# A change to a kernel

A Trainium2 kernel in raw Bass. Each change is traced through the code before it is run; then its result is given, and at the end why.

## The inputs

From the reference program:

~~~python
kernel_name = 'mk_adaln_ffn_d4_seqx_r8_c55d27'
~~~

The reference program's inputs, by name, type and shape:

~~~text
x: float32 [64, 32, 512]
itok_B_3_7: int32 [64]
itok_B_2_6: int32 [64]
itok_Bx16_0_63: int32 [64, 16]
itok_B_207_1644: int32 [64]
itok_B_0_30: int32 [64]
L0_cond_weight: float32 [8, 512, 512]
L0_ffn_gate_w: float32 [512, 8]
L0_ffn_up_w: float32 [512, 1024]
L0_ffn_down_w: float32 [1024, 512]
L0_ffn_fc1_w: float32 [512, 256]
L0_ffn_fc2_w: float32 [256, 512]
L0_ffn_expert_w: float32 [256, 256]
L0_ffn_ln_gamma: float32 [512]
L0_ffn_ln_beta: float32 [512]
L1_cond_W_gate: float32 [1376, 512]
L1_cond_W_up: float32 [1376, 512]
L1_cond_W_down: float32 [512, 1376]
L1_cond_A_gate: float32 [1, 16, 16, 512]
L1_cond_B_gate: float32 [1, 16, 1376, 16]
L1_cond_A_up: float32 [1, 16, 16, 512]
L1_cond_B_up: float32 [1, 16, 1376, 16]
L1_cond_A_down: float32 [1, 16, 16, 1376]
L1_cond_B_down: float32 [1, 16, 512, 16]
L1_ffn_W_base: float32 [512, 512]
L1_ffn_b_base: float32 [512]
L1_ffn_W_gate: float32 [8, 512]
L1_ffn_W_thr: float32 [1, 512]
L1_ffn_b_thr: float32 [1]
L1_ffn_A: float32 [8, 16, 512]
L1_ffn_B: float32 [8, 512, 16]
L2_cond_Wq: float32 [4096, 512]
L2_cond_Wk: float32 [1024, 512]
L2_cond_Wv: float32 [1024, 512]
L2_cond_Wo: float32 [512, 4096]
L2_cond_q_norm_w: float32 [128]
L2_cond_k_norm_w: float32 [128]
L2_cond_k_cache: float32 [64, 32, 8, 128]
L2_cond_v_cache: float32 [64, 32, 8, 128]
L2_ffn_W_base: float32 [512, 512]
L2_ffn_b_base: float32 [512]
L2_ffn_W_router: float32 [8, 512]
L2_ffn_A: float32 [8, 16, 512]
L2_ffn_B: float32 [8, 512, 16]
L3_cond_weights: float32 [32, 32, 32]
L3_ffn_W: float32 [512, 512]
L3_ffn_bias: float32 [512]
L3_ffn_A: float32 [16, 16, 512]
L3_ffn_Bf: float32 [16, 512, 16]
L3_ffn_coeffs: float32 [16]
L3_ffn_scales: float32 [16]
~~~

## The kernel

This version passes the check below. Parts that the changes do not touch are left out, as marked.

~~~python
from contextlib import ExitStack
import numpy as np
import concourse.bass as bass
from concourse import mybir
F32 = mybir.dt.float32
F32R = mybir.dt.float32r
I32 = mybir.dt.int32
U32 = mybir.dt.uint32
ALU = mybir.AluOpType
ACT = mybir.ActivationFunctionType
AX = mybir.AxisListType.X
P = 128
NT = 16
NB = 64
D = 512
FT = 11
SCALE = 1.0 / float(np.sqrt(128))
S_ = slice(None)
class Stage:
    def __init__(self, nc, name):
        self.nc, self.name = nc, name
        self.mem, self.marks = ExitStack(), ExitStack()
        self.sems = []
    def sb(self, name, shape, dt=F32):
        return self.mem.enter_context(self.nc.sbuf_tensor(f"{self.name}_{name}", shape, dt))
    def ps(self, name, shape):
        return self.mem.enter_context(self.nc.psum_tensor(f"{self.name}_{name}", shape, F32))
    def pair(self, name, shape):
        return self.sb(name + "H", shape, F32R), self.sb(name + "L", shape, F32R)
    def sem(self, name):
# ... lines 31 to 47 stand in the diff
    def sem(self, k):
        return self.sems[k % self.n]
    def at(self, k, part=None):
        return 16 * (self.each * (k // self.n) + (part or self.each))
    def landed(self, k, part=None):
        return self.sem(k), self.at(k, part)
class Chain:
    def __init__(self, sem):
        self.sem, self.n = sem, 0
# ... lines 57 to 61 left out
class Weights:
    def __init__(self, st, n, cols, tiles, name="stage"):
        self.tiles = tiles
        self.raw = st.slots(name, n, [P, cols])
        self.hi, self.lo_v, self.lo_g = st.sem(name + "_hi"), st.sem(name + "_lov"), st.sem(name + "_log")
# ... lines 67 to 69 left out
    def view(self, k):
        h = self.tiles[k][0]
        kn, n = h.shape[1], h.shape[2]
# ... lines 73 to 84 left out
    def fetch(self, sp, k):
        if k >= self.raw.n:
            self.ready(sp, k - self.raw.n)
        sp.dma_start(self.view(k), self.tiles[k][2]).then_inc(self.raw.sem(k), 16)
    def high(self, act, k):
        act.wait_ge(self.raw.sem(k), self.raw.at(k))
        act.activation(self.tiles[k][0], self.view(k), ACT.Copy).then_inc(self.hi, 1)
    def low(self, e, k):
        h, l, _ = self.tiles[k]
        e.wait_ge(self.hi, k + 1)
        e.tensor_tensor(l, self.view(k), h.bitcast(F32), ALU.subtract).then_inc(self.lo_g if self.by_pool(k) else self.lo_v, 1)
class Front:
    def __init__(self, st, src, ident, ahead, dst, sems=None):
        self.src, self.ident, self.dst = src, ident, dst
        self.nat = st.slots("nat", ahead, [P, D], sems=sems)
        self.ps = [st.ps(f"frontp{i}", [P, 4, P]) for i in range(2)]
        self.turned, self.hi, self.lo = st.sem("turned"), st.sem("front_hi"), st.sem("front_lo")
    def fetch(self, sp, t):
        if t >= self.nat.n:
            sp.wait_ge(self.turned, t - self.nat.n + 1)
        sp.dma_start(self.nat[t][:, :], self.src[t * P:(t + 1) * P, :]).then_inc(self.nat.sem(t), 16)
    def gather(self, pool, t, rows):
        if t >= self.nat.n:
            pool.wait_ge(self.turned, t - self.nat.n + 1)
        pool.indirect_dma_start(self.nat[t][:, :], None, self.src,
                                bass.IndirectOffsetOnAxis(ap=rows[:, t:t + 1], axis=0)).then_inc(self.nat.sem(t), 16)
# ... lines 111 to 117 left out
    def high(self, act, t):
        act.wait_ge(self.turned, t + 1)
        act.activation(self.dst(t)[0], self.ps[t % 2][:, :, :], ACT.Copy).then_inc(self.hi, 1)
    def low(self, dve, t):
        h, l = self.dst(t)
        dve.wait_ge(self.hi, t + 1)
        dve.tensor_tensor(l, self.ps[t % 2][:, :, :], h.bitcast(F32), ALU.subtract).then_inc(self.lo, 1)
def sl(pair, *at):
    return pair[0][at], pair[1][at]
def mm3(pe, out, ks, start=True, stop=True):
    n = 3 * len(ks)
    for m, ((ah, al), (bh, bl)) in enumerate(ks):
        for z, (a, b) in enumerate(((ah, bh), (ah, bl), (al, bh))):
            i = pe.matmul(out, a, b, start=start and m + z == 0, stop=stop and 3 * m + z == n - 1)
    return i
def low_part(e, pair, src):
    return e.tensor_tensor(pair[1], src, pair[0].bitcast(F32), ALU.subtract)
# ... lines 135 to 138 left out
def l0_cond(nc, A, S):
    st = Stage(nc, "l0c")
# ... lines 141 to 163 left out
    x_hi, x_lo, mm, copied = st.sem("x_hi"), st.sem("x_lo"), st.sem("mm"), st.sem("copied")
# ... lines 165 to 169 left out
    with nc.Block() as block:
# ... lines 171 to 190 left out
        def _(act):
            r = [act.alloc_register(f"actlane{m}") for m in range(8)]
            def high(s):
                if s >= NG:
                    return
                if s >= NX:
                    act.wait_ge(mm, s - NX + 1)
                if s % 2 == 0:
                    act.reg_load(r[0:min(8, NL - 4 * s)], src[0:1, 4 * s:min(4 * s + 8, NL)])
                for j in range(4):
                    v = act.snap(r[4 * (s % 2) + j], min_val=0, max_val=NB - 1)
                    act.activation(lane(xm[s % NX][0], j), xs[:, :, bass.ds(v * 32, 32)], ACT.Copy).then_inc(x_hi, 1)
# ... lines 203 to 221 left out
            def low(s):
                if s >= NG:
                    return
                if s % 2 == 0:
                    dve.reg_load(r[0:min(8, NL - 4 * s)], src[0:1, 4 * s:min(4 * s + 8, NL)])
                for j in range(4):
                    v = dve.snap(r[4 * (s % 2) + j], min_val=0, max_val=NB - 1)
                    h, l = (lane(z, j) for z in xm[s % NX])
                    dve.wait_ge(x_hi, 4 * s + j + 1)
                    dve.tensor_tensor(l, xs[:, :, bass.ds(v * 32, 32)], h.bitcast(F32), ALU.subtract).then_inc(x_lo, 1)
# ... lines 232 to 273 left out
        def _(pe):
# ... lines 275 to 285 left out
            def group(s, k, passes, first=False, last=False):
                at = own[s % 8] + k * 8 * D
# ... lines 288 to 316 left out
def l0_ffn(nc, A, S, before):
    st = Stage(nc, "l0f")
# ... lines 319 to 329 left out
    half = st.sb("eps", [P, 2])
# ... lines 331 to 370 left out
    def bank(cb, i):
        return pw[(24 * cb + i) % 6]
# ... lines 373 to 567 left out
def l1_up(nc, A, S, before):
    st = Stage(nc, "l1u")
    ident, _ = S["ident"]
    C, NC = 256, 8
# ... lines 572 to 578 left out
    xT = [st.pair(f"xT{i}", [P, 4, C]) for i in range(2)]
# ... lines 580 to 593 left out
    before_x = S["x1_stores"]
# ... lines 595 to 602 left out
    def bank(*key):
        return pw[use[key] % 6][:, 0:C]
    def bank_free(pe, *key):
        u = use[key] - 6
        if u >= 0:
            kind, c, i = used[u]
# ... lines 609 to 791 left out
def l1_down(nc, A, S, before):
    st = Stage(nc, "l1d")
    C = 256
# ... lines 795 to 821 left out
    def bank(cb, i):
        return pw[(6 * cb + i) % 8]
# ... lines 824 to 830 left out
    with nc.Block() as block:
# ... lines 832 to 834 left out
            def fetch(cb, ks):
                for k in ks:
                    i = FT * cb + k
                    if i >= 4:
                        a_ready(sp, i - 4)
                    sp.dma_start(raw[i][:, :], S["act"][k * P:(k + 1) * P, cb * D:(cb + 1) * D]).then_inc(raw.sem(i), 16)
# ... lines 841 to 875 left out
            def low(cb, ks):
                for k in ks:
                    if k % 2:
                        i = FT * cb + k
                        pool.wait_ge(a_hi, i + 1)
                        low_part(pool, sl(ap[i % NA], S_, S_), raw[i][:, :]).then_inc(a_lo_g, 1)
# ... lines 882 to 890 left out
        def _(act):
            def high(cb, ks):
                for k in ks:
                    i = FT * cb + k
                    act.wait_ge(*raw.landed(i))
                    if i >= NA:
                        act.wait_ge(a_used, i - NA + 1)
                    act.activation(ap[i % NA][0][:, :], raw[i][:, :], ACT.Copy).then_inc(a_hi, 1)
# ... lines 899 to 925 left out
            def low(cb, ks):
                for k in ks:
                    if k % 2 == 0:
                        i = FT * cb + k
                        dve.wait_ge(a_hi, i + 1)
                        low_part(dve, sl(ap[i % NA], S_, S_), raw[i][:, :]).then_inc(a_lo_v, 1)
# ... lines 932 to 1010 left out
class Rope:
    def __init__(self, st, A, S):
        self.A = A
        self.posi, self.posi_in = st.const("posi", [P, NT], I32)
        self.pcol, self.pcol_in = st.const("pcol", [P, 1])
        self.invf, self.invf_in = st.const("invf", [P, 64])
        self.ws = {n: st.const(f"w{n}", [P, P]) for n in ("q", "k")}
        self.pos = st.sb("pos", [P, NT])
        self.fr, self.kk = st.sb("fr", [P, NT, 64]), st.sb("kk", [P, NT, 64])
        self.angle, self.sines, self.made_v, self.made_g = (st.sem(n) for n in ("angle", "sines", "rope_v", "rope_g"))
        self.tabs = S["rope"]
        S["rope_made"] = self.made_v, self.made_g
    def fetch(self, sp):
        sp.dma_start(self.posi[:, :], self.A["seqcol"]).then_inc(self.posi_in, 16)
        sp.dma_start(self.pcol[:, :], self.A["pcol"]).then_inc(self.pcol_in, 16)
        sp.dma_start(self.invf[:, :], self.A["invf"]).then_inc(self.invf_in, 16)
        for n in ("q", "k"):
            w, w_in = self.ws[n]
            sp.dma_start(w[:, :], row_bc(self.A[f"{n}norm"], P)).then_inc(w_in, 16)
    def weights(self, n, lo):
        half = slice(0, 64) if lo else slice(64, P)
        return self.ws[n][0][:, half].unsqueeze(1).broadcast_to([P, NT, 64])
    def on_vector(self, dve):
# ... lines 1034 to 1064 left out
        dve.tensor_scalar(kk, kk, -1.0, float(np.pi / 2), ALU.mult, ALU.add).then_inc(angle, 1)
# ... lines 1066 to 1081 left out
        if tt in (8, 9):
# ... lines 1083 to 1088 left out
class Blocks:
    def __init__(self, st, A, S):
        self.A = A
        self.bd = S["bd"]
        self.wg, self.wg_in = S["wg"]
        self.jm, self.jm_in = st.const("jm", [P, 4])
        self.wx = st.sb("wx", [P, NT, 4, 32])
        self.masked, self.hi, self.lo = st.sem("wx_masked"), st.sem("bd_hi"), st.sem("bd_lo")
        S["bd_made"] = self.lo
    def fetch(self, sp):
        sp.dma_start(self.jm[:, :], self.A["jmask"]).then_inc(self.jm_in, 16)
    def on_vector(self, dve):
        dve.wait_ge(self.wg_in, 16 * NB)
        dve.wait_ge(self.jm_in, 16)
        for m in range(4):
# ... lines 1104 to 1108 left out
            low_part(dve, sl(self.bd, S_, gs, S_, S_), self.wx[:, gs, :, :]).then_inc(self.lo, 1)
            yield
    def on_scalar(self, act, tt):
        if 2 <= tt < 6:
            m = tt - 2
            gs = slice(4 * m, 4 * m + 4)
            act.wait_ge(self.masked, 4 * m + 4)
            act.activation(self.bd[0][:, gs, :, :], self.wx[:, gs, :, :], ACT.Copy).then_inc(self.hi, 1)
    def on_pool(self, pool, tt):
        pass
def moe(nc, A, S, before, kind, Beside):
    st = Stage(nc, f"moe{kind}")
    beside = Beside(st, A, S)
# ... lines 1122 to 1131 stand in the diff
    po = [st.ps(f"po{i}", [P, D]) for i in range(2)]
    sm = [st.sb(f"sm{i}", [P, 64]) for i in range(4)]
# ... lines 1134 to 1136 left out
    xr = st.slots("xr", 6, [P, D], each=2)
    w = Weights(st, 2, 2048, [(*sl(gc, S_, S_, S_), rows_of(A[f"gc{kind}"], 0, 4)),
                              (*sl(base, S_, S_, S_), rows_of(A[f"base{kind}"], 0, 4)),
                              (*sl(bt, S_, S_, S_), A[f"bt{kind}"].unsqueeze(1))])
    bias, bias_in = st.const("bias", [P, D])
# ... lines 1142 to 1151 left out
    with nc.Block() as block:
        @block.sync
        def _(sp):
            def fetch(tt):
                if tt < NT:
                    if tt >= 6:
                        sp.wait_ge(d_lo, tt - 5)
                    sp.dma_start(dr[tt][:, :, :], rows_of(S["d"], 0, 4)[:, :, tt * P:(tt + 1) * P]).then_inc(dr.sem(tt), 16)
            def old(tt):
                if tt < NT:
                    if tt >= 6:
                        sp.wait_ge(*xr.landed(tt - 6, 2))
# ... lines 1164 to 1169 left out
            for k in range(first, end):
                sp.wait_ge(*before_d.landed(k))
# ... lines 1172 to 1175 left out
            sp.dma_start(bias[:, :], row_bc(A[f"b{kind}"], D)).then_inc(bias_in, 16)
# ... lines 1177 to 1188 left out
        def _(pool):
            w.low(pool, 2)
            pool.wait_ge(bias_in, 16)
            for tt in range(NT):
                pool.wait_ge(*xr.landed(tt, 1))
# ... lines 1194 to 1236 left out
        def _(dve):
# ... lines 1238 to 1295 left out
            def lora(tt):
                if tt < NT:
                    dve.wait_ge(h_hi, tt + 1)
                    low_part(dve, sl(hT[tt % 4], S_, S_), pt[tt % 2][:, 0:P]).then_inc(h_lo, 1)
# ... lines 1300 to 1323 left out
        def _(pe):
            def gates(tt):
                if tt < NT:
# ... lines 1327 to 1329 left out
                    mm3(pe, pl[tt % 4][:, 0:G + P], [(sl(dT[tt % 8], S_, k, S_), sl(gc, S_, k, S_)) for k in range(4)]).then_inc(gate_mm, 1)
# ... lines 1331 to 1341 left out
            for tt in range(NT):
# ... lines 1343 to 1347 left out
                mm3(pe, ps[:, :], [(sl(dT[tt % 8], S_, k, S_), sl(base, S_, k, S_)) for k in range(4)], stop=False)
                lora(tt + 1)
                pe.wait_ge(h_lo, tt + 1)
                mm3(pe, ps[:, :], [(sl(hT[tt % 4], S_, S_), sl(bt, S_, 0, S_))], start=False).then_inc(out_mm, 1)
# ... lines 1352 to 1354 left out
    S[dst + "_stores"] = xr
    return st
# ... lines 1357 to 1365 stand in the diff
    nat = st.slots("nat", 2, [P, D])
    tabs = S["rope"]
    made_v, made_g = S["rope_made"]
    qs = [st.sb(f"qs{i}", [P, 5, P]) for i in range(2)]
    vs = st.slots("vs", 2, [P, P])
# ... lines 1371 to 1374 left out
    qo = st.slots("qo", 2, [P, 4, 2, P], F32R)
    ko = st.slots("ko", 2, [P, 2, P], F32R)
    half_set, x_turned, x_hi, x_lo = (st.sem(n) for n in ("half_set", "x_turned", "x_hi", "x_lo"))
    qkv_mm, q_copied, v_copied, squared, turned_by = (st.sem(n) for n in ("qkv_mm", "q_copied", "v_copied", "squared", "rotated"))
    summed, varied, rooted, cosed, joined, scaled = (st.sem(n) for n in ("summed", "varied", "rooted", "cosed", "joined", "scaled"))
    turned, o_hi, o_lo = (st.sem(n) for n in ("turned", "o_hi", "o_lo"))
    st0, st0_in = S["stage"]
# ... lines 1382 to 1387 stand in the diff
        if n < NT - 2:
            use["x", n + 2] = len(use)
# ... lines 1390 to 1392 left out
    def bank(*key):
        return pt[use[key] % 2]
    with nc.Block() as block:
        @block.sync
        def _(sp):
# ... lines 1398 to 1402 left out
            def stores(n):
                hg, tt = steps[n]
                half, h4 = divmod(hg, 4)
                sp.wait_ge(o_lo, 2 * n + 1)
                sp.dma_start(S["qT"][half, 4 * tt:4 * tt + 4, :, h4, :].rearrange("b d x -> d b x"),
                             qo[n][:, :, :, :].rearrange("p b z x -> p b (z x)").bitcast(F32)).then_inc(qo.sem(n), 16)
# ... lines 1409 to 1416 stand in the diff
            x_tile(1)
            w.fetch(sp, 3)
# ... lines 1419 to 1426 stand in the diff
                    w.fetch(sp, 4 * hg + 4 + begin[tt])
                sp.wait_ge(v_copied, n + 1)
                sp.dma_start(S["vn"][tt * P:(tt + 1) * P, hg * P:(hg + 1) * P], vs[n][:, :]).then_inc(vs.sem(n), 16)
# ... lines 1430 to 1435 stand in the diff
        def _(pool):
            pool.memset(half[:, :], -0.5).then_inc(half_set, 1)
            w.low(pool, 2)
            pool.wait_ge(half_set, 1)
            pool.wait_ge(made_v, 4)
            lo, hi = slice(0, 64), slice(64, P)
            for n, (hg, tt) in enumerate(steps):
# ... lines 1443 to 1454 left out
                pool.tensor_tensor(f[:, 10:15], f[:, 5:10], half[:, :], ALU.pow).then_inc(rooted, 1)
        @block.scalar
        def _(act):
            def high(k):
                if k >= 8:
                    act.wait_ge(qkv_mm, NT * (k // 4 - 1))
                w.high(act, k)
# ... lines 1462 to 1468 stand in the diff
                act.wait_ge(rooted, n + 1)
                for h in range(5):
                    act.activation(o[:, h, :], o[:, h, :], ACT.Copy, scale=f[:, 10 + h:11 + h]).then_inc(scaled, 1)
            def turned_parts(n):
                ps = bank("q", n)
                act.wait_ge(turned, n + 1)
                if n >= 2:
                    act.wait_ge(*qo.landed(n - 2))
                act.activation(qo[n][:, :, 0, :].rearrange("p b (h s) -> p h b s", h=4),
                               ps[:, 0:4, :].rearrange("p h (b s) -> p h b s", b=4), ACT.Copy).then_inc(o_hi, 1)
                if n >= 2:
                    act.wait_ge(*ko.landed(n - 2))
                act.activation(ko[n][:, 0, :], ps[:, 4, :], ACT.Copy).then_inc(o_hi, 1)
# ... lines 1482 to 1485 left out
            for n, (hg, tt) in enumerate(steps):
# ... lines 1487 to 1491 left out
                act.wait_ge(qkv_mm, n + 1)
# ... lines 1493 to 1495 left out
                act.activation(q[:, :, :].rearrange("p h d -> p (h d)"), ps[:, 0:640], ACT.Copy).then_inc(q_copied, 1)
                if n >= 2:
                    act.wait_ge(*vs.landed(n - 2))
                act.activation(vs[n][:, :], ps[:, 640:768], ACT.Copy).then_inc(v_copied, 1)
# ... lines 1500 to 1502 left out
                act.activation(sq[n % 2][:, :, :], q[:, :, :], ACT.Square).then_inc(squared, 1)
                if n >= 1:
# ... lines 1505 to 1510 stand in the diff
        @block.vector
        def _(dve):
# ... lines 1513 to 1519 stand in the diff
                low_part(dve, [qo[n][:, :, z, :].rearrange("p b (h s) -> p h b s", h=4) for z in range(2)],
                         ps[:, 0:4, :].rearrange("p h (b s) -> p h b s", b=4)).then_inc(o_lo, 1)
                dve.wait_ge(o_hi, 2 * n + 2)
                low_part(dve, [ko[n][:, z, :] for z in range(2)], ps[:, 4, :]).then_inc(o_lo, 1)
# ... lines 1524 to 1529 left out
            for n, (hg, tt) in enumerate(steps):
# ... lines 1531 to 1545 left out
                dve.tensor_tensor(o[:, 4, :], q[:, 4, :], tabs["k"][0][:, tt, :], ALU.mult).then_inc(cosed, 1)
                dve.wait_ge(cosed, 2 * n + 2)
                dve.wait_ge(turned_by, 4 * n + 4)
# ... lines 1549 to 1554 stand in the diff
        def _(pe):
            def bank_free(*key):
                u = use[key] - 2
                if u >= 0:
                    kind, i = used[u]
                    if kind == "x":
                        pe.wait_ge(x_lo, i + 1)
                    else:
                        pe.wait_ge(o_lo, 2 * i + 2)
            def tokens(t):
                if t < NT:
                    pe.wait_ge(*nat.landed(t))
                    bank_free("x", t)
                    for k in range(4):
                        i = pe.transpose(bank("x", t)[:, k, :], nat[t][:, k * P:(k + 1) * P], ident[:, :])
                    i.then_inc(x_turned, 1)
            def turn(n):
                pe.wait_ge(scaled, 5 * n + 5)
                bank_free("q", n)
                for h in range(5):
                    i = pe.transpose(bank("q", n)[:, h, :], qn[n % 3][:, h, :], ident[:, :])
                i.then_inc(turned, 1)
# ... lines 1577 to 1583 stand in the diff
                if tt == 0:
                    w.ready_to(pe, 4 * hg + 3)
# ... lines 1586 to 1592 stand in the diff
            turn(N - 2)
# ... lines 1594 to 1600 stand in the diff
    KV = 17 * 32
    G = 2 * NB
    U = G * 4
# ... lines 1604 to 1611 stand in the diff
    iota, iota_in = st.const("iota", [P, KV])
# ... lines 1613 to 1622 stand in the diff
    ps_s = [st.ps(f"s{i}", [P, 1024]) for i in range(2)]
    ps_t = [st.ps(f"t{i}", [P, 4, P]) for i in range(2)]
# ... lines 1625 to 1631 left out
    chunk_hi, chunk_v, chunk_g = (st.sem(n) for n in ("chunk_hi", "chunk_v", "chunk_g"))
    pages_v, pages_g, keyed, masked, cleared = (st.sem(n) for n in ("pages_v", "pages_g", "keyed", "masked", "cleared"))
    score_mm, maxed, negated, exped = (st.sem(n) for n in ("score_mm", "maxed", "negated", "exped"))
    inverted, scaled, newed = (st.sem(n) for n in ("inverted", "scaled", "newed"))
    turned, new_turned, t_copied, new_copied, pv_mm, o_copied = (
# ... lines 1637 to 1652 stand in the diff
        if g >= 2:
            e.wait_ge(score_mm, 4 * (g - 1))
        e.reg_load(r[0:len(js)], tab[0:1, b * 16 + js[0]:b * 16 + js[0] + len(js)])
        for m, j in enumerate(js):
            v = e.snap(r[m], min_val=0, max_val=63)
            e.tensor_copy(K[:, j:j + 1, :, :].rearrange("p a z n -> p a (z n)"),
                          Kall[:, bass.ds(v, 1), :, :].rearrange("p a z n -> p a (z n)")).then_inc(mark, 1)
    def chunk_tiles(n):
        half, m = divmod(n, 4)
        return [Kall[:, 16 * m:16 * m + 16, z, :] for z in range(2)]
# ... lines 1663 to 1665 left out
    with nc.Block() as block:
        @block.sync
        def _(sp):
# ... lines 1669 to 1675 stand in the diff
                half, b = divmod(g, NB)
# ... lines 1677 to 1684 stand in the diff
            def fetch_new_values(g):
                half, b = divmod(g, NB)
# ... lines 1687 to 1690 left out
                for h in range(4):
                    sp.dma_start(Nr[g][32 * h:32 * h + 32, h, :],
                                 S["vn"][b * 32:(b + 1) * 32, (4 * half + h) * P:(4 * half + h + 1) * P]).then_inc(Nr.sem(g), 16)
# ... lines 1694 to 1709 stand in the diff
                    half, b = divmod(pv // 4, NB)
                    k = pv // 8
                    sp.wait_ge(o_copied, pv + 1)
                    sp.dma_start(S["ao"][16 * half:16 * half + 16, :, b // 2 * 64:(b // 2 + 1) * 64].rearrange("h d t -> d h t"),
                                 ao[k][:, :, :, :].rearrange("p g h t -> p (g h) t")).then_inc(ao.sem(k), 16)
                if sc is not None:
                    g, hg = divmod(sc, 4)
                    if hg == 1:
# ... lines 1718 to 1723 stand in the diff
        @block.gpsimd
# ... lines 1725 to 1740 stand in the diff
                if hg == 1:
                    if g >= 2:
                        pool.wait_ge(pv_mm, 4 * (g - 1))
                    pool.indirect_dma_start(Vr[g][:, :], None, A["v"],
                                            bass.IndirectOffsetOnAxis(ap=rows[:, half, b:b + 1], axis=0)).then_inc(Vr.sem(g), 16)
                n = g + 1
                if n < G and n != NB and hg == 0:
                    page_copies(pool, r, n, range(4, 16), pages_g)
                if change.get(sc) == 5:
                    low(5)
                if change.get(sc) == 7:
                    for m in range(4, 8):
                        chunk_done(pool, m)
                    page_copies(pool, r, n, range(10, 16), pages_g)
        @block.scalar
# ... lines 1756 to 1768 stand in the diff
                    act.wait_ge(turned, tr + 1)
                    if tr >= 2:
                        act.wait_ge(pv_mm, tr - 1)
                    act.activation(ptr[tr % 2][:, :, :], ps_t[tr % 2][:, :, :], ACT.Copy).then_inc(t_copied, 1)
                if pv is not None:
                    g, hg = divmod(pv, 4)
                    k = pv // 8
                    act.wait_ge(pv_mm, pv + 1)
                    if pv % 8 == 0 and k >= 2:
                        act.wait_ge(*ao.landed(k - 2))
                    act.activation(ao[k][:, hg, :, 32 * (g % 2):32 * (g % 2) + 32],
                                   ps_x[pv % 2][:, P:256].rearrange("p (h s) -> p h s", h=4), ACT.Copy).then_inc(o_copied, 1)
                if sc is not None:
# ... lines 1782 to 1787 left out
                    if sc in change:
                        high(change[sc])
        @block.vector
# ... lines 1791 to 1808 stand in the diff
            for h in range(2):
# ... lines 1810 to 1824 stand in the diff
                    g, hg = divmod(sc, 4)
                    s = str_[sc % 4]
# ... lines 1827 to 1869 left out
        def _(pe):
            for i in range(U + LV):
                sc, nm, tr, pv = units(i)
                if sc is not None:
                    g, hg = divmod(sc, 4)
                    Q, K, s = Qr[g], Kr[g % 2], ps_s[sc % 2]
                    c = slice(32 * hg, 32 * hg + 32)
                    if hg == 0:
                        pe.wait_ge(*Qr.landed(g))
                        pe.wait_ge(pages_v, copied_v(g))
                        pe.wait_ge(pages_g, copied_g(g))
                        pe.wait_ge(keyed, g + 1)
# ... lines 1882 to 1915 left out
def l2_out(nc, A, S, before):
    st = Stage(nc, "l2o")
# ... lines 1918 to 1925 left out
    N = len(steps)
# ... lines 1927 to 1929 left out
    with nc.Block() as block:
        @block.sync
        def _(sp):
            def fetch(n):
                if n < N:
                    cb, k = steps[n]
                    if n >= 6:
                        sp.wait_ge(a_lo, n - 5)
                    sp.dma_start(a[n][:, :], S["ao"][k, :, cb * D:(cb + 1) * D]).then_inc(a.sem(n), 16)
                    if weights_at(n) is not None:
                        w.fetch(sp, weights_at(n))
# ... lines 1941 to 1958 left out
        def _(act):
            def high(n):
                if n < N:
                    act.wait_ge(*a.landed(n))
                    if n >= 4:
                        act.wait_ge(out_mm, n - 3)
                    act.activation(parts[n % 4][0][:, :], a[n][:, :], ACT.Copy).then_inc(a_hi, 1)
# ... lines 1966 to 1985 left out
            def low(n):
                if n < N:
                    dve.wait_ge(a_hi, n + 1)
                    low_part(dve, sl(parts[n % 4], S_, S_), a[n][:, :]).then_inc(a_lo, 1)
# ... lines 1990 to 2017 left out
def l3(nc, A, S, before):
    st = Stage(nc, "l3")
    base = st.pair("base", [P, 4, D])
# ... lines 2021 to 2028 left out
    sc, sc_in = st.const("sc", [P, 2])
# ... lines 2030 to 2038 left out
    x_hi, x_lo, biased, c_mm, c_hi, c_lo, out_mm, added = (
        st.sem(n) for n in ("x_hi", "x_lo", "biased", "c_mm", "c_hi", "c_lo", "out_mm", "added"))
    b_scaled, b_hi, b_lo, a_hi, a_lo = (st.sem(n) for n in ("b_scaled", "b_hi", "b_lo", "a_hi", "a_lo"))
    fold_mm, folded, base_hi, base_lo = (st.sem(n) for n in ("fold_mm", "folded", "base_hi", "base_lo"))
    before_x = S["x3_stores"]
    with nc.Block() as block:
# ... lines 2045 to 2105 left out
        def _(dve):
# ... lines 2107 to 2131 left out
            for k in range(4):
                dve.wait_ge(base_hi, k + 1)
                low_part(dve, sl(base, S_, k, S_), whole[:, k, :]).then_inc(base_lo, 1)
# ... lines 2135 to 2144 left out
        def _(pe):
            def mixed(tt):
                if tt < NT:
                    pe.wait_ge(x_lo, tt + 1)
# ... lines 2149 to 2156 left out
            for k in range(4):
                if k >= 2:
                    pe.wait_ge(folded, k - 1)
                mm3(pe, pm[k % 2][:, :], [(sl(a3, S_, m, slice(k * P, (k + 1) * P)), sl(b3, S_, m, S_)) for m in range(2)]).then_inc(fold_mm, 1)
# ... lines 2161 to 2163 left out
            for tt in range(NT):
# ... lines 2165 to 2169 left out
                mm3(pe, po[tt % 3][:, :], [(sl(cT[tt % 3], S_, k, S_), sl(base, S_, k, S_)) for k in range(4)]).then_inc(out_mm, 1)
# ... lines 2171 to 2174 left out
def build(nc, A, out):
    def dram(name, shape, dt=F32):
        return nc.dram_tensor(name, shape, dt, kind="Internal").ap()
    S = {"y0": dram("s_y0", (P * (NB // 4 + 7), D))}
# ... lines 2179 to 2185 left out
    for n in ("x1", "x2", "x3"):
        S[n] = dram("s_" + n, (2048, D))
    outer = ExitStack()
    with outer:
        S["wg"] = (outer.enter_context(nc.sbuf_tensor("wg", [P, NT, 32], F32)), outer.enter_context(nc.semaphore("wgs")))
        S["gather_in"] = [outer.enter_context(nc.semaphore(f"gather_in{i}")) for i in range(4)]
        S["values_in"] = [outer.enter_context(nc.semaphore(f"values_in{i}")) for i in range(2)]
        S["lanes"] = outer.enter_context(nc.sbuf_tensor("lanes", [P, NT], I32))
        S["ident"] = (outer.enter_context(nc.sbuf_tensor("ident", [P, P], F32)), outer.enter_context(nc.semaphore("s_ident")))
        st = l0_cond(nc, A, S)
        st = l0_ffn(nc, A, S, st)
# ... lines 2197 to 2203 stand in the diff
            st = moe(nc, A, S, st, 1, Rope)
            st = l2_qkv(nc, A, S, st)
        st = l2_attn(nc, A, S, st)
        stage.close()
        st = l2_out(nc, A, S, st)
        with ExitStack() as mid:
            S["bd"] = tuple(mid.enter_context(nc.sbuf_tensor(f"bd{q}", [P, NT, 4, 32], F32R)) for q in "HL")
            st = moe(nc, A, S, st, 2, Blocks)
            l3(nc, A, S, st)
def kernel(**inputs):
# ... lines 2214 to 2246 left out
    wq = inputs["L2_cond_Wq"].reshape(8, 512, D)
# ... lines 2248 to 2274 left out
    A = {n: nc.dram_tensor("in_" + n, a.shape, mybir.dt.from_np(a.dtype), kind="ExternalInput").ap()
         for n, a in arrays.items()}
# ... lines 2277 to 2280 left out
~~~

## The check

Each version is built for the chip and then run in the instruction-level simulator with its race detector on. The run must end, and the outputs must be finite and agree with the reference within bounds. A version can fail by a data race, a semaphore race, a deadlock, NaN or inf, wrong values, a read of memory that it has not written, or a refusal by the build. The simulator fills memory that was never written with NaN and refuses most reads of bytes that still belong to an earlier tile. The race detector takes semaphore waits and drains, with what follows from them, as order. Queue order serves between TensorE's matmuls and transposes, except in the row-tile case below; on another engine it does not order a compute instruction's write after an earlier compute instruction's read, whatever the distance. It also counts as data races, when nothing orders them, two engines on one PSUM bank and 32-partition quadrant, reads included; two matmuls from different row tiles of one tiling mode into one bank and quadrant; and two Pool instructions in which different Q7 cores both read or both write the same 16 partitions, the cores being counted from each operand's start partition. A wait on an engine's compute instruction covers its earlier compute instructions. Most reads of SBUF or PSUM bytes last written under another tensor's name are refused, padding included.

## Change 1, to the kernel above

~~~diff
--- before.py
+++ after.py
@@ -31,17 +31,17 @@
         s = self.marks.enter_context(self.nc.semaphore(f"{self.name}_{name}"))
         self.sems.append(s)
         return s
-    def slots(self, name, n, shape, dt=F32, each=1, sems=None):
-        return Slots(self, name, n, shape, dt, each, sems)
+    def slots(self, name, n, shape, dt=F32, each=1, sems=None, bufs=None):
+        return Slots(self, name, n, shape, dt, each, sems, bufs)
     def const(self, name, shape, dt=F32):
         return self.sb(name, shape, dt), self.sem(name)
     def clear(self, sp):
         for s in self.sems:
             sp.sem_clear(s)
 class Slots:
-    def __init__(self, st, name, n, shape, dt, each, sems):
+    def __init__(self, st, name, n, shape, dt, each, sems, bufs):
         self.n, self.each = n, each
-        self.bufs = [st.sb(f"{name}{i}", shape, dt) for i in range(n)]
+        self.bufs = bufs or [st.sb(f"{name}{i}", shape, dt) for i in range(n)]
         self.sems = sems or [st.sem(f"{name}{i}") for i in range(n)]
     def __getitem__(self, k):
         return self.bufs[k % self.n]
@@ -1122,10 +1122,18 @@
     G = 10 if kind == 1 else 8
     src, dst = ("x1", "x2") if kind == 1 else ("x2", "x3")
     ident, _ = S["ident"]
-    base = st.pair("base", [P, 4, D])
-    gc = st.pair("gc", [P, 4, G + P])
-    bt = st.pair("bt", [P, 1, D])
-    dT = [st.pair(f"dT{i}", [P, 4, P]) for i in range(8)]
+    pair = st.pair
+    if kind == 1:
+        room = S["cache"][:, :, :, :].rearrange("p a z n -> p (a z n)")
+        taken = [0]
+        def pair(name, shape):
+            n = int(np.prod(shape[1:]))
+            at, taken[0] = taken[0], taken[0] + 2 * n
+            return tuple(room[:, at + z * n:at + z * n + n].rearrange("p (a n) -> p a n", a=shape[1]) for z in range(2))
+    base = pair("base", [P, 4, D])
+    gc = pair("gc", [P, 4, G + P])
+    bt = pair("bt", [P, 1, D])
+    dT = [pair(f"dT{i}", [P, 4, P]) for i in range(8)]
     dr = st.slots("dr", 6, [P, 4, P])
     pl = [st.ps(f"pl{i}", [P, D]) for i in range(4)]
     pt = [st.ps(f"pt{i}", [P, D]) for i in range(2)]
@@ -1357,9 +1365,14 @@
 def l2_qkv(nc, A, S, before):
     st = Stage(nc, "l2q")
     ident, _ = S["ident"]
-    xT = st.pair("xT", [P, 4, 2048])
-    wq = [st.pair(f"w{i}", [P, 4, 768]) for i in range(2)]
+    K0, (q0, q0_in), (kn0, kn0_in) = S["keys"], S["q0"], S["kn0"]
+    home = S["cache"][:, :, :, :].rearrange("p (t a) z n -> p t z a n", z=2, a=4)
+    xT = [(home[:, t, 0], home[:, t, 1]) for t in range(NT)]
+    wq = [(K0[:, 0:12, :, :].rearrange("p a z n -> p (a z n)").rearrange("p (k n) -> p k n", k=4),
+           S["head"][:, :].rearrange("p (k n) -> p k n", k=4)), st.pair("w1", [P, 4, 768])]
     w = Weights(st, 3, 768, [(*sl(wq[hg % 2], S_, slice(k, k + 1), S_), rows_of(A["wqkv"][hg], k, 1)) for hg in range(8) for k in range(4)])
+    tab, tab_in = st.const("tab", [1, 16], I32)
+    part_hi, part_lo = st.sem("part_hi"), st.sem("part_lo")
     pa = [st.ps(f"pa{i}", [P, 1024]) for i in range(2)]
     pt = [st.ps(f"pt{i}", [P, 8, P]) for i in range(2)]
     half = st.sb("eps", [P, 5])
@@ -1382,6 +1395,12 @@
     before_x = S["x2_stores"]
     steps = [(hg, tt) for hg in range(8) for tt in range(NT)]
     N = len(steps)
+    def key_part(i, z):
+        if i < 4:
+            return K0[:, 4 * i:4 * i + 4, z, :]
+        return S["cache"][:, 4 * (i - 4):4 * (i - 3), z, :]
+    def key_part_in(i):
+        return st0_in[i % 4], 64 + 16 * (i // 4)
     begin, finish = {0: 0, 1: 1, 6: 2, 8: 3}, {5: 0, 7: 1, 10: 2, 12: 3}
     use = {("x", 0): 0, ("x", 1): 1}
     for n in range(N + 2):
@@ -1409,8 +1428,19 @@
                 sp.wait_ge(o_lo, 2 * n + 2)
                 sp.dma_start(S["kn"][half, tt, :, h4, :],
                              ko[n][:, :, :].rearrange("p z x -> p (z x)").bitcast(F32)).then_inc(ko.sem(n), 16)
+            def page(j):
+                if j % 8 == 0:
+                    sp.reg_load(r, tab[0:1, j:j + 8])
+                v = sp.snap(r[j % 8], min_val=0, max_val=63)
+                sp.dma_start(st0[:, j:j + 1, :], A["kT"][0, bass.ds(v, 1)].rearrange("a p n -> p a n")).then_inc(st0_in[j // 4], 16)
+            def cache_pages(i):
+                sp.wait_ge(part_lo, i - 3)
+                sp.dma_start(st0[:, 4 * (i % 4):4 * (i % 4) + 4, :],
+                             A["kT"][0, 4 * (i - 4):4 * (i - 3)].rearrange("a p n -> p a n")).then_inc(st0_in[i % 4], 16)
+            r = [sp.alloc_register(f"sppage{m}") for m in range(8)]
             for k in range(3):
                 w.fetch(sp, k)
+            sp.dma_start(tab[:, :], A["table"].rearrange("(a n) -> a n", a=1)[:, 0:16]).then_inc(tab_in, 16)
             for k in range(10, 16):
                 sp.wait_ge(*before_x.landed(k))
             x_tile(0)
@@ -1419,8 +1449,18 @@
             x_tile(2)
             x_tile(3)
             for n, (hg, tt) in enumerate(steps):
-                if n == 7 * NT:
-                    sp.dma_start(st0[:, :, :], A["kT"][0, 0:16].rearrange("a p n -> p a n")).then_inc(st0_in, 16)
+                if n == 5 * NT:
+                    sp.wait_ge(tab_in, 16)
+                if hg == 5:
+                    page(tt)
+                if hg == 7 and tt >= 1:
+                    cache_pages(tt + 3)
+                if n == 7 * NT + 1:
+                    sp.wait_ge(qkv_mm, 7 * NT)
+                    sp.wait_ge(*qo.landed(3 * NT))
+                    sp.dma_start(q0.rearrange("p h z x -> p h (z x)").bitcast(F32), S["qT"][0, 0]).then_inc(q0_in, 16)
+                    sp.wait_ge(*ko.landed(3 * NT))
+                    sp.dma_start(kn0.rearrange("p h z x -> p h (z x)").bitcast(F32), S["kn"][0, 0]).then_inc(kn0_in, 16)
                 if hg == 0:
                     x_tile(tt + 4)
                 if hg < 7 and tt in begin:
@@ -1430,6 +1470,7 @@
                 if n >= 2:
                     stores(n - 2)
             stores(N - 2)
+            cache_pages(19)
             stores(N - 1)
             before.clear(sp)
         @block.gpsimd
@@ -1462,7 +1503,7 @@
             def tokens(t):
                 if t < NT:
                     act.wait_ge(x_turned, t + 1)
-                    act.activation(xT[0][:, :, t * P:(t + 1) * P], bank("x", t)[:, 0:4, :], ACT.Copy).then_inc(x_hi, 1)
+                    act.activation(xT[t][0], bank("x", t)[:, 0:4, :], ACT.Copy).then_inc(x_hi, 1)
             def scale(n):
                 o, f = qn[n % 3], r5[n % 3]
                 act.wait_ge(joined, n + 1)
@@ -1505,6 +1546,13 @@
                     scale(n - 1)
                 if n >= 2:
                     turned_parts(n - 2)
+                if hg == 7:
+                    act.wait_ge(*key_part_in(tt))
+                    if tt < 4:
+                        act.wait_ge(qkv_mm, 7 * NT)
+                    else:
+                        act.wait_ge(qkv_mm, 7 * NT + tt - 3)
+                    act.activation(key_part(tt, 0), st0[:, 4 * (tt % 4):4 * (tt % 4) + 4, :], ACT.Copy).then_inc(part_hi, 1)
             scale(N - 1)
             turned_parts(N - 2)
             turned_parts(N - 1)
@@ -1513,7 +1561,7 @@
             def tokens(t):
                 if t < NT:
                     dve.wait_ge(x_hi, t + 1)
-                    low_part(dve, sl(xT, S_, S_, slice(t * P, (t + 1) * P)), bank("x", t)[:, 0:4, :]).then_inc(x_lo, 1)
+                    low_part(dve, xT[t], bank("x", t)[:, 0:4, :]).then_inc(x_lo, 1)
             def turned_parts(n):
                 ps = bank("q", n)
                 dve.wait_ge(o_hi, 2 * n + 1)
@@ -1549,6 +1597,9 @@
                 dve.tensor_tensor(o[:, :, :], o[:, :, :], r[:, :, :], ALU.add).then_inc(joined, 1)
                 if n >= 2:
                     turned_parts(n - 2)
+                if hg == 7:
+                    dve.wait_ge(part_hi, tt + 1)
+                    low_part(dve, [key_part(tt, z) for z in range(2)], st0[:, 4 * (tt % 4):4 * (tt % 4) + 4, :]).then_inc(part_lo, 1)
             turned_parts(N - 2)
             turned_parts(N - 1)
         @block.tensor
@@ -1577,7 +1628,6 @@
             tokens(0)
             tokens(1)
             for n, (hg, tt) in enumerate(steps):
-                c = slice(tt * P, (tt + 1) * P)
                 if hg == 0:
                     tokens(tt + 2)
                     pe.wait_ge(x_lo, tt + 1)
@@ -1586,7 +1636,7 @@
                 if n >= 2:
                     pe.wait_ge(v_copied, n - 1)
                 for cols in (slice(0, 512), slice(512, 768)):
-                    i = mm3(pe, pa[n % 2][:, cols], [(sl(xT, S_, k, c), sl(wq[hg % 2], S_, k, cols)) for k in range(4)])
+                    i = mm3(pe, pa[n % 2][:, cols], [(sl(xT[tt], S_, k, S_), sl(wq[hg % 2], S_, k, cols)) for k in range(4)])
                 i.then_inc(qkv_mm, 1)
                 if n >= 2:
                     turn(n - 2)
@@ -1594,7 +1644,7 @@
             turn(N - 1)
     st.mem.close()
     before.marks.close()
-    S["qkv_stores"] = [(r, N - 2 + i) for r in (qo, ko, vs) for i in range(2)]
+    S["qkv_stores"] = qo, ko, vs
     return st
 def l2_attn(nc, A, S, before):
     st = Stage(nc, "l2a")
@@ -1604,8 +1654,8 @@
     LT, LV = 5, 6
     ident, _ = S["ident"]
     st0, st0_in = S["stage"]
-    stage = [(st0, st0_in)] + [st.const(f"stage{i}", [P, 16, P]) for i in range(2)]
-    Kall = st.sb("Kall", [P, NB, 2, P], F32R)
+    stage = [(st0, st.sem("stage0"))] + [st.const(f"stage{i}", [P, 16, P]) for i in (1, 2)]
+    Kall, K0, (q0, q0_in), (kn0, kn0_in) = S["cache"], S["keys"], S["q0"], S["kn0"]
     tab, tab_in = st.const("tab", [1, NB * 16], I32)
     tabx, tabx_in = st.const("tabx", [P, NB], I32)
     pr, pr_in = st.const("pr", [P, 2])
@@ -1613,10 +1663,10 @@
     seqi, seqi_in = st.const("seqi", [P, NB], I32)
     rows, rows_set = st.const("rows", [P, 2, NB], I32)
     seq, seq_set = st.const("seq", [P, NB])
-    Kr = [st.sb(f"K{i}", [P, 17, 2, P], F32R) for i in range(2)]
+    Kr = [K0, st.sb("K1", [P, 17, 2, P], F32R)]
     Vr = st.slots("V", 2, [P, 4 * D], sems=S["values_in"])
-    Qr = st.slots("Q", 2, [P, 4, 2, P], F32R)
-    kr = st.slots("kn", 1, [P, 4, 2, P], F32R)
+    Qr = st.slots("Q", 2, None, bufs=[q0, st.sb("Q1", [P, 4, 2, P], F32R)], sems=[q0_in, st.sem("Q1")])
+    kr = st.slots("kn", 1, None, bufs=[kn0], sems=[kn0_in])
     Nr = st.slots("vn", 2, [P, 4, P], each=4)
     Br = [st.sb(f"B{i}", [P, KV]) for i in range(2)]
     ao = st.slots("ao", 2, [P, 4, 4, 64])
@@ -1637,16 +1687,16 @@
         st.sem(n) for n in ("turned", "new_turned", "t_copied", "new_copied", "pv_mm", "o_copied"))
     change = {4 * (NB - 2) + 2: 4, 4 * (NB - 2) + 3: 5, 4 * (NB - 1): 6, 4 * (NB - 1) + 2: 7}
     def by_pool(n):
-        return n in (1, 5)
+        return n == 5
     def chunk_done(e, n):
         if by_pool(n):
-            e.wait_ge(chunk_g, 1 if n == 1 else 2)
+            e.wait_ge(chunk_g, 1)
         else:
-            e.wait_ge(chunk_v, {0: 1, 2: 2, 3: 3, 4: 4, 6: 5, 7: 6}[n])
+            e.wait_ge(chunk_v, {3: 1, 4: 2, 6: 3, 7: 4}[n])
     def copied_v(g):
-        return 4 * (g + 1) + 6 * (2 if g >= NB else 1)
+        return 4 * g + (6 if g >= NB else 0)
     def copied_g(g):
-        return 12 * (g + 1) - 6 * (2 if g >= NB else 1)
+        return 12 * g - (6 if g >= NB else 0)
     def page_copies(e, r, g, js, mark):
         half, b = divmod(g, NB)
         K = Kr[g % 2]
@@ -1669,7 +1719,7 @@
             def start_chunk(n):
                 half, m = divmod(n, 4)
                 buf, sem = stage[n % 3]
-                if n >= 3:
+                if n >= 6:
                     chunk_done(sp, n - 3)
                 sp.dma_start(buf[:, :, :], A["kT"][half, 16 * m:16 * m + 16].rearrange("a p n -> p a n")).then_inc(sem, 16)
             def fetch(g):
@@ -1677,8 +1727,7 @@
                 if b % 4 == 0:
                     if g:
                         sp.wait_ge(keyed, g)
-                    sp.dma_start(kr[g // 4][:, :, :, :].rearrange("p h z x -> p h (z x)").bitcast(F32),
-                                 S["kn"][half, b // 4]).then_inc(kr.sem(g // 4), 16)
+                    sp.dma_start(kn0.rearrange("p h z x -> p h (z x)").bitcast(F32), S["kn"][half, b // 4]).then_inc(kr.sem(g // 4), 16)
                 if g >= 2:
                     sp.wait_ge(score_mm, 4 * (g - 1))
                 sp.dma_start(Qr[g][:, :, :, :].rearrange("p h z x -> p h (z x)").bitcast(F32), S["qT"][half, b]).then_inc(Qr.sem(g), 16)
@@ -1694,16 +1743,11 @@
             sp.dma_start(tab[:, :], A["table"].rearrange("(a n) -> a n", a=1)).then_inc(tab_in, 16)
             sp.dma_start(tabx[:, :], A["tabx"]).then_inc(tabx_in, 16)
             sp.dma_start(pr[:, :], A["p8"]).then_inc(pr_in, 16)
-            start_chunk(1)
-            start_chunk(2)
             sp.dma_start(iota[:, :], A["iota544"]).then_inc(iota_in, 16)
             sp.dma_start(seqi[:, :], row_bc(A["seq"], NB)).then_inc(seqi_in, 16)
-            start_chunk(3)
-            for r, k in S["qkv_stores"]:
-                sp.wait_ge(*r.landed(k))
-            fetch(0)
-            for n in range(4, 7):
-                start_chunk(n)
+            for r in S["qkv_stores"]:
+                for k in range(8 * NT - 2, 8 * NT):
+                    sp.wait_ge(*r.landed(k))
             for i in range(U + LV):
                 sc, nm, tr, pv = units(i)
                 if pv is not None and pv % 8 == 7:
@@ -1718,6 +1762,8 @@
                         fetch_new_values(g)
                     if hg == 0 and g + 1 < G:
                         fetch(g + 1)
+                    if sc in (4, 8, 12):
+                        start_chunk(sc // 4 + 3)
                     if change.get(sc) == 4:
                         start_chunk(7)
             before.clear(sp)
@@ -1725,16 +1771,13 @@
         def _(pool):
             r = [pool.alloc_register(f"poolpage{m}") for m in range(12)]
             def low(n):
-                pool.wait_ge(chunk_hi, n + 1)
+                pool.wait_ge(chunk_hi, n - 2)
                 low_part(pool, chunk_tiles(n), stage[n % 3][0][:, :, :]).then_inc(chunk_g, 1)
             for z in Nr.bufs:
                 pool.memset(z[:, :, :], 0.0).then_inc(cleared, 1)
             pool.wait_ge(rows_set, 2)
             pool.wait_ge(tab_in, 16)
-            low(1)
-            for n in range(4):
-                chunk_done(pool, n)
-            page_copies(pool, r, 0, range(10, 16), pages_g)
+            chunk_done(pool, 3)
             for sc in range(U):
                 g, hg = divmod(sc, 4)
                 half, b = divmod(g, NB)
@@ -1756,13 +1799,15 @@
         def _(act):
             def high(n):
                 buf, sem = stage[n % 3]
-                act.wait_ge(sem, 16 * (n // 3 + 1))
-                if n >= 4:
+                if n == 3:
+                    for z in st0_in:
+                        act.wait_ge(z, 128)
+                else:
+                    act.wait_ge(sem, 32 if n == 7 else 16)
                     act.wait_ge(pages_v, copied_v(NB - 1))
                     act.wait_ge(pages_g, copied_g(NB - 1))
                 act.activation(chunk_tiles(n)[0], buf[:, :, :], ACT.Copy).then_inc(chunk_hi, 1)
-            for n in range(4):
-                high(n)
+            high(3)
             for i in range(U + LV):
                 sc, nm, tr, pv = units(i)
                 if tr is not None:
@@ -1791,18 +1836,23 @@
         def _(dve):
             r = [dve.alloc_register(f"dvepage{m}") for m in range(8)]
             def low(n):
-                dve.wait_ge(chunk_hi, n + 1)
+                dve.wait_ge(chunk_hi, n - 2)
                 low_part(dve, chunk_tiles(n), stage[n % 3][0][:, :, :]).then_inc(chunk_v, 1)
-            def mask(g):
+            def new_keys(g):
                 half, b = divmod(g, NB)
                 dve.wait_ge(*kr.landed(g // 4))
                 if g >= 2:
                     dve.wait_ge(score_mm, 4 * (g - 1))
                 dve.tensor_copy(Kr[g % 2][:, 16, :, :].rearrange("p z (h s) -> p h z s", h=4),
-                                kr[0][:, :, :, 32 * (b % 4):32 * (b % 4) + 32]).then_inc(keyed, 1)
+                                kn0[:, :, :, 32 * (b % 4):32 * (b % 4) + 32]).then_inc(keyed, 1)
+            def mask(g):
+                half, b = divmod(g, NB)
+                if g:
+                    new_keys(g)
                 if g >= 2:
                     dve.wait_ge(maxed, 4 * (g - 1))
                 dve.tensor_scalar(Br[g % 2][:, :], iota[:, :], seq[:, b:b + 1], -1e30, ALU.is_ge, ALU.mult).then_inc(masked, 1)
+            new_keys(0)
             dve.wait_ge(tabx_in, 16)
             dve.wait_ge(pr_in, 16)
             dve.wait_ge(tab_in, 16)
@@ -1810,15 +1860,11 @@
                 dve.tensor_scalar(rows[:, h, :], tabx[:, :], 8.0, pr[:, h:h + 1], ALU.mult, ALU.add).then_inc(rows_set, 1)
             dve.wait_ge(seqi_in, 16)
             dve.tensor_copy(seq[:, :], seqi[:, :]).then_inc(seq_set, 1)
-            for n in (0, 2, 3):
-                low(n)
-            for n in range(4):
-                chunk_done(dve, n)
-            page_copies(dve, r, 0, range(5), pages_v)
-            page_copies(dve, r, 0, range(5, 10), pages_v)
             dve.wait_ge(iota_in, 16)
             dve.wait_ge(seq_set, 1)
             mask(0)
+            low(3)
+            chunk_done(dve, 3)
             for i in range(U + LV):
                 sc, nm, tr, pv = units(i)
                 if sc is not None:
@@ -2197,7 +2243,14 @@
         st = l1_up(nc, A, S, st)
         st = l1_down(nc, A, S, st)
         stage = ExitStack()
-        S["stage"] = stage.enter_context(nc.sbuf_tensor("stage", [P, 16, P], F32)), outer.enter_context(nc.semaphore("s_stage"))
+        S["stage"] = (stage.enter_context(nc.sbuf_tensor("stage", [P, 16, P], F32)),
+                      [outer.enter_context(nc.semaphore(f"s_stage{i}")) for i in range(4)])
+        S["cache"] = stage.enter_context(nc.sbuf_tensor("cache", [P, NB, 2, P], F32R))
+        S["keys"] = stage.enter_context(nc.sbuf_tensor("keys", [P, 17, 2, P], F32R))
+        S["head"] = stage.enter_context(nc.sbuf_tensor("head", [P, 3072], F32R))
+        for i, n in enumerate(("q0", "kn0")):
+            S[n] = (S["head"][:, 1024 * i:1024 * i + 1024].rearrange("p (h z x) -> p h z x", h=4, z=2),
+                    outer.enter_context(nc.semaphore(f"s_{n}")))
         with ExitStack() as mid:
             S["rope"] = {n: tuple(mid.enter_context(nc.sbuf_tensor(f"{t}{n}", [P, NT, P], F32)) for t in ("cos", "sin"))
                          for n in ("q", "k")}
~~~

### Trace

1. Hunks in order.
- `slots`/`Slots` accept `bufs`.
- `moe` kind 1 puts base, gc, bt and dT into `S["cache"]`.
- `l2_qkv` puts xT in cache, w0 high in `K0` pages 0 to 11 and w0 low in `head`. It adds `tab`, `part_hi` and `part_lo`.
- `key_part` and `key_part_in` are new helpers; `page`, `cache_pages` and the q0/kn0 loads are new on SP. Activation and Vector get a part step in hg 7, and xT is indexed per tile.
- `l2_attn` takes cache, keys, q0 and kn0 from outside. Chunks 0 to 2, the g=0 page copies and `fetch(0)` go, chunk counts are renumbered, and `new_keys` is split out of `mask`.
- `build` adds four stage semaphores, cache (65536 B), keys (17408 B) and head (12288 B).

2. Does the moe carve fit? base takes 2·2048 elements, gc 2·552, bt 2·512 and dT 8·2·512. The sum is 14416, below 16384. Each view is `[P, a, n]` in F32R, as `st.pair` gave, and `sl`, `bitcast` and `h.shape` see the same ranks.

3. Do the qkv views match? `home` with t=16, a=4 gives `[P,4,P]` per tile: xT[t] high is cache pages 4t to 4t+3 at z=0, low at z=1. w0 high is 12·256 = 3072 elements, and head is 3072 wide. The partition stays in dim 0 throughout.

4. Who fills st0? At n=80 SP waits `tab_in` 16. `page(j)` reloads eight registers at j=0 and 8, takes a fresh snap each time, and increments `st0_in[j // 4]`, four times 16 = 64. Part i waits `64+16*(i//4)`: part 0 waits 64, part 4 waits 80, part 15 waits 112. `cache_pages(i)` waits `part_lo, i - 3`, so part 4 waits 1 and part 19 waits 16. Each quarter of st0 has then been read by both engines, since the low step waited for the high one. Parts 16 to 19 bring every semaphore to 128, what `high(3)` waits. No later increment can stand in for an earlier one.

5. Are the destinations free? Parts 0 to 2 overwrite w0 high, last used in hg 6; Activation waits `qkv_mm, 7 * NT` = 112. Part 4 overwrites xT[0], last read by n=112, and waits 113. Part 15 overwrites xT[11], last read by n=123, and waits 124. Vector follows through `part_hi`. Exact in all three.

6. q0 and kn0 land in head at n=113 after `qkv_mm` 112, so w0 low is dead. DRAM `qT[0,0]` comes from n=0, 16, 32 and 48, all slot 0. `qo.landed(48)` is 16·25 = 400, and slot reuse makes those stores sequential. `ko` is the same. Hidden reads of head after this: hg 7 uses w1 only.

7. Can SP block the loop? At hg 7, tt, SP waits for Vector's part tt-1. That needs Activation's step n-1, whose `vs.landed(n - 3)` and `qo.landed(n - 5)` come from SP trips n-3. At the end `stores(N - 2)` precedes `cache_pages(19)`, whose part 15 lies inside Vector's loop, before its tail. No cycle appears.

8. Attention chunks. chunk_hi goes 3→1, 4→2, 5→3, 6→4, 7→5, matching `n - 2`. chunk_v goes 3:1, 4:2, 6:3, 7:4 in Vector's order; chunk_g gives 5:1. Stage semaphores: chunk 4 on stage1 16, 5 on stage2 16, 6 on the new stage0 16, 7 on stage1 32. `start_chunk(6)` waits chunk 3, `start_chunk(7)` waits chunk 4. All agree.

9. Page counts. With g=0 gone, Vector copies 4 per g and 10 at g=64: 63·4+10 = 262 = 4·64+6. Pool: 63·12+6 = 762 = 12·64-6. At g=0 the waits are for 0 and pass at once. K0 pages 0 to 15 were filled in qkv under the name keys, and page 16 by `new_keys(0)`, guarded by `keyed`. Page copies for g=1 read Kall pages 0 to 47 from qkv and 48 to 63 after `chunk_done(.., 3)`. g=2 overwrites K0 after score_mm 4.

10. q0_in is 16 for slot use 0, then 32 at g=2 after score_mm 4. kn0_in is 16, then 32 at g=4 after keyed 4. Names stage1, stage2, Q1 and K1 are distinct.

11. Was `fetch(0)` also a gate? It followed the wait on the qkv stores, so every score waited for them. Now unit 0 can start earlier. In flight are the last reads of qo, ko and vs. With cache, keys and head below, attention's own space starts at 106048 B: stages to 122432, V to about 163800, Nr to about 172000, Br to about 176300, ao to about 184500. In qkv, vs lies near 182000 (under ao slot 1, first written for g=2, after `fetch(1)`, which follows the store waits). qo lies near 201000 if the omitted scratch is about 18 KB. Attention's omitted scratch starts at 184500; whether g=0's score buffers reach 201000 lies in lines 1625 to 1631. Not shown.

12. The same question for moe into qkv: `w.fetch(sp, 0..2)` and the tab load precede `before_x.landed`, while xr stores 10 to 15 may still read. New qkv raw spans about 163392 to 172608. xr starts at 161760 plus the omitted buffers of lines 1134 to 1136, so an overlap needs those under about 10.8 KB. The lines are not shown. The l1_down stores beside moe's early loads are equally undetermined.

13. Space in qkv: the outer tensors are 2624, the shared block 103424, rope 32768, w1 24576, raw 9216, nat 4096, qs 5120, vs 1024, qo 8192 and ko 2048, or 193088. Omitted scratch of about 18 KB would leave about 2 KB under about 208 KiB. The total cannot be closed from the print.

14. Weighing: every printed count, slot and view closes. The riskiest new access is part 4's write over xT[0], closed by `act.wait_ge(qkv_mm, 7 * NT + tt - 3)`. What remains is placement: reused bytes under stores in flight, first in qkv's early loads, then in attention's unit 0, and the tight space in qkv. None is established by a printed line. The forecast is a pass, with a data race as the main alternative.

Verdict before the run: it passes the check (chance of passing: 57 in 100).

### Result

The version failed with a data race.

~~~text
RaceCondition: Single-core race (core 0)
WRITE(l2q_eps) without proper synchronization with prior op READ(moe1_xr1) that updates moe1_xr1 to 96, but this WRITE only waited on moe1_xr1 >= 80 since its last clear or decrement (16 increments before that are not counted). The prior op is SDMA packets on HWDGE queue of SP (qSPDynamicHW) engines 0,1,2,3,4,5,6,7,8,9,10,11,12,13,14,15 (#625 on engine 0).
Prior Instruction I-15609 :  SP DMACopy wait:S[moe1_added]>=14 out=[dt.float32@s_x2_set+851968:[[512, 128], [1, 512]]] in=[dt.float32@moe1_xr1_set:[[512, 128], [1, 512]]] queue=qSPDynamicHW mode=Copy oob_is_err=True cce_op=AluOpType.bypass single_packet=False ant_dge_precooked=True  update:S[moe1_xr1]+=16
Current Instruction I-17948 :  PL Memset out=[dt.float32@l2q_eps_set:[[5, 128], [1, 5]]] mode=Const constant=3204448256  update:S[l2q_half_set]++1
~~~

## Trying a fix

The prior read is the store of moe tile 13 from `moe1_xr1`. `xr.at(13)` is 16·(2·2+2) = 96, while the ordering seen by the detector reaches only 80, the load of that tile. The write is Pool's `memset(half)`, the tensor `l2q_eps`, which has no wait in front. Moving moe's pairs into `S["cache"]`, together with `l2_qkv`'s xT and w0 into cache, `K0` and `head`, put `xr` under it. Step 12 suspected only SP's early loads. By its sizes `raw` ends near 172608 and `tab` and eps follow, so an `xr1` that covers eps likely puts `raw` slot 2 over `xr0`. Pool and SP each need the six store waits before their first write. Likewise, dropping `fetch(0)` took from attention's unit 0 its wait for the last qkv stores; a wait on PE gates all score buffers.

~~~diff
--- before.py
+++ after.py
@@ -1439,9 +1439,9 @@
                              A["kT"][0, 4 * (i - 4):4 * (i - 3)].rearrange("a p n -> p a n")).then_inc(st0_in[i % 4], 16)
             r = [sp.alloc_register(f"sppage{m}") for m in range(8)]
+            for k in range(10, 16):
+                sp.wait_ge(*before_x.landed(k))
             for k in range(3):
                 w.fetch(sp, k)
             sp.dma_start(tab[:, :], A["table"].rearrange("(a n) -> a n", a=1)[:, 0:16]).then_inc(tab_in, 16)
-            for k in range(10, 16):
-                sp.wait_ge(*before_x.landed(k))
             x_tile(0)
             x_tile(1)
@@ -1476,4 +1476,6 @@
         @block.gpsimd
         def _(pool):
+            for k in range(10, 16):
+                pool.wait_ge(*before_x.landed(k))
             pool.memset(half[:, :], -0.5).then_inc(half_set, 1)
             w.low(pool, 2)
@@ -1915,4 +1917,7 @@
         @block.tensor
         def _(pe):
+            for r in S["qkv_stores"]:
+                for k in range(8 * NT - 2, 8 * NT):
+                    pe.wait_ge(*r.landed(k))
             for i in range(U + LV):
                 sc, nm, tr, pv = units(i)
~~~

Tiles 10 to 15 hold the last store of each `xr` slot, so eps, `raw` and `tab` are written only after all of them. The stores were issued earlier, so the waits cannot deadlock, and `before.clear(sp)` comes after work that depends on Pool and PE. No space or count changes. The run stopped at the start of qkv, so the cache, key and attention parts remain untried; a later race in left-out lines, such as early loads of `l2_out` under `ao`, is the main risk. Chance of passing: 72 in 100.

The patched version passed the check.

The run confirms that the reported race is gone and that none follows; no chip ran it. The Pool hunk cures the fault. The SP and PE hunks were not tested alone. "Pool and SP each need the six store waits" goes too far: the message asks of Pool only the wait on tile 13's store, and the need is unproven for SP, whose fetches share the stores' queue. The PE hunk guesses at left-out score buffers. Both add order, for the early loads and for attention's unit 0.

## Why change 1 failed

A slot's load count does not cover its store, and the DMA page of the Trainium skill agrees that only the full count tells that a DMA is done. Before the change placement alone protected the memset: from the stages' common start `half` lay at 123904, and `xr` ended at 92896 plus the unprinted buffers. On a chip, nothing would stop -0.5 from entering x2 through the store in flight (not run).

The trace in hindsight. Step 12 went wrong by stopping early. It asked the right question about `xr` stores 10 to 15, but tested only SP's `w.fetch` and the tab load. No step visited Pool's first line, `pool.memset(half[:, :], -0.5).then_inc(half_set, 1)`, printed with nothing before it.

Its own numbers led there. Raw ends at 172608, `half` follows at 172672, and `xr` spans 12288 bytes from 161760 plus the unprinted buffers. So some `xr` slot covers `half` whenever those buffers stay under 10912 bytes. `hT`, four pairs of `[P, P]`, would account for 4096 of them if it is declared there. Step 14 repeated the gap: it called part 4's write the riskiest new access and, for `l2_qkv`, left only the early loads and the tight space open.

The message puts the unprinted part between about 6.8 and 8.9 KB, so raw's last slot also lies over an `xr` slot. That does not make the fetch a race: within one ring a later packet's write comes after an earlier packet's read. Store and fetch share SP's queue, and if each partition goes to the same engine in both, which is likely for two transfers of 128 partitions, they are ordered. The `tab` load writes a single partition and may be spread over other engines than the one that reads that partition for the store, so this argument does not cover it. The patched version adds waits there and before attention's unit 0, so its run settles neither the SP suspicion nor the placement question of step 11.

To carry over. When a change shrinks or moves a stage's buffers, check every engine's first write in the next stage against the stores of the old one still in flight, small constants set by `memset` included. A wait on a slot's load count does not cover its store.
